# A change to a kernel

A Trainium2 kernel in Tile for eight cores. Each change is traced through the code before it is run; then its result is given, and at the end why.

## The inputs

From the reference program:

~~~python
kernel_name = 'mk_prb_d1_jaxref_r4_65530d'
_drawn_inputs = setup_float32
def setup_float32(seed: int=0):
    np.random.seed(seed)
    _w = jnp.asarray
    def _L0_attn_setup():
        import jax, jax.numpy as jnp
        import numpy as np
        B, S, D_MODEL, N_HEADS = (2, 512, 512, 16)
        HEAD_DIM = D_MODEL // N_HEADS
        ROPE_BASE = 10000.0
        def _rope_cos_sin(seq_len, head_dim, dtype):
            inv_freq = 1.0 / ROPE_BASE ** (jnp.arange(0, head_dim, 2, dtype=jnp.float32) / head_dim)
            t = jnp.arange(seq_len, dtype=jnp.float32)
            freqs = jnp.outer(t, inv_freq)
            emb = jnp.concatenate([freqs, freqs], axis=-1)
            return (jnp.cos(emb).astype(dtype), jnp.sin(emb).astype(dtype))
        def _rotate_half(x):
            half = x.shape[-1] // 2
            return jnp.concatenate([-x[..., half:], x[..., :half]], axis=-1)
        def _apply_rope(q, k):
            cos, sin = _rope_cos_sin(q.shape[2], q.shape[3], q.dtype)
            cos = cos[None, None]
            sin = sin[None, None]
            q = q * cos + _rotate_half(q) * sin
            k = k * cos + _rotate_half(k) * sin
            return (q, k)
        key = jax.random.key(0)
        kx, kq, kk, kv, ko = jax.random.split(key, 5)
        s = 1.0 / np.sqrt(D_MODEL)
        return {'x': jax.random.normal(kx, (B, S, D_MODEL), dtype=jnp.float32), 'Wq': jax.random.normal(kq, (D_MODEL, D_MODEL), dtype=jnp.float32) * s, 'Wk': jax.random.normal(kk, (D_MODEL, D_MODEL), dtype=jnp.float32) * s, 'Wv': jax.random.normal(kv, (D_MODEL, D_MODEL), dtype=jnp.float32) * s, 'Wo': jax.random.normal(ko, (D_MODEL, D_MODEL), dtype=jnp.float32) * s}
    _L0_attn_in = _L0_attn_setup()
    def _L0_ffn_setup():
        import jax, jax.numpy as jnp
        import numpy as np
        NUM_EXPERTS_PER_TOK = 2
        key = jax.random.key(0)
        k1, k2, k3, k4 = jax.random.split(key, 4)
        B, S, D, O, E = (4, 512, 512, 512, 8)
        x = jax.random.normal(k1, (B, S, D), dtype=jnp.float32)
        gate_w = jax.random.normal(k2, (E, D), dtype=jnp.float32) * (1.0 / np.sqrt(D))
        expert_w = jax.random.normal(k3, (E, O, D), dtype=jnp.float32) * (1.0 / np.sqrt(D))
        expert_b = jax.random.normal(k4, (E, O), dtype=jnp.float32) * 0.01
        return {'x': x, 'gate_w': gate_w, 'expert_w': expert_w, 'expert_b': expert_b}
    _L0_ffn_in = _L0_ffn_setup()
    _d = {'L0_attn_x': _L0_attn_in['x'], 'L0_attn_Wq': _L0_attn_in['Wq'], 'L0_attn_Wk': _L0_attn_in['Wk'], 'L0_attn_Wv': _L0_attn_in['Wv'], 'L0_attn_Wo': _L0_attn_in['Wo'], 'L0_ffn_gate_w': _L0_ffn_in['gate_w'], 'L0_ffn_expert_w': _L0_ffn_in['expert_w'], 'L0_ffn_expert_b': _L0_ffn_in['expert_b']}
    _x0 = _d['L0_attn_x']
    _d['L0_attn_x'] = jax.random.normal(jax.random.fold_in(jax.random.key(0), 1), (8, 512, 512), dtype=_x0.dtype)
    del _x0
    return _d
def setup_float32(seed=0):
    import zlib
    import numpy as np
    out = dict(_drawn_inputs(seed))
    spreads = {}
    factors = {'L0_ffn_expert_b': 8.0}
    for name, (base, spread) in spreads.items():
        noise = np.random.default_rng([zlib.crc32(name.encode()), seed]).standard_normal(out[name].shape)
        drawn = base * np.exp(spread * noise) if base else spread * noise
        out[name] = jnp.asarray(drawn.astype(out[name].dtype))
    for name, factor in factors.items():
        out[name] = (out[name] * factor).astype(out[name].dtype)
    return out
def setup_inputs():
    return {k: jnp.asarray(v).astype(jnp.bfloat16) for k, v in setup_float32(0).items()}
~~~

## The kernel

This version passes the check below.

~~~python
import numpy as np
from concourse import mybir
from concourse.libnrt import (
    PhysicalAddress,
    get_dma_mask_from_physical,
    logical_to_physical_core_id,
)
DT = mybir.dt
BF = DT.bfloat16
FH = DT.float16
F32 = DT.float32
I32 = DT.int32
U16 = DT.uint16
AF = mybir.ActivationFunctionType
ALU = mybir.AluOpType
ET = mybir.EngineType
AX = mybir.AxisListType
S, D, H, HD, E = 512, 512, 16, 32, 8
NT = S // 128
def input_shard_spec():
    return {"L0_attn_x": (("core_a", "core_b", "hbm"), None, None)}
def _rope_tables():
    import ml_dtypes
    inv = 1.0 / 10000.0 ** (np.arange(0, HD, 2, dtype=np.float32) / HD)
    fr = np.outer(np.arange(S, dtype=np.float32), inv)
    emb = np.concatenate([fr, fr], axis=-1).T
    t = np.concatenate([np.tile(np.cos(emb), (4, 1)), np.tile(np.sin(emb), (4, 1))], axis=1)
    return t.astype(ml_dtypes.bfloat16)
def _mats():
    import ml_dtypes
    perm = np.zeros((128, 128), np.float32)
    for q in range(4):
        for o in range(32):
            if o < 16:
                perm[32 * q + o + 16, 32 * q + o] = -1.0
            else:
                perm[32 * q + o - 16, 32 * q + o] = 1.0
    ident = np.eye(128, dtype=np.float32)
    before = np.triu(np.ones((128, 128), np.float32), 1)
    ones = np.ones((128, 128), np.float32)
    return np.concatenate([ident, perm, before, ones], axis=1).astype(ml_dtypes.bfloat16)
def _consts():
    import ml_dtypes
    sel = np.zeros((128, 8, 128), np.float32)
    for e in range(8):
        sel[e, e, :] = 1.0
    io8 = np.tile(np.arange(8, dtype=np.float32), (128, 1))
    t = np.concatenate([_rope_tables().astype(np.float32), sel.reshape(128, 1024), io8], axis=1)
    return t.astype(ml_dtypes.bfloat16)
def kernel(tc, ins, outs):
    nc = tc.nc
    x_d = ins["L0_attn_x"]
    out = outs[0]
    v, sc, g, pe = nc.vector, nc.scalar, nc.gpsimd, nc.tensor
    d_mats = nc.inline_tensor(_mats())
    d_cst = nc.inline_tensor(_consts())
    scale = 1.0 / float(np.sqrt(np.float32(HD)))
    with (
        tc.sbuf_pool(name="sb", bufs=1) as sb,
        tc.sbuf_pool(name="wk", bufs=3) as wk,
        tc.psum_pool(name="pss", bufs=2) as pss,
        tc.psum_pool(name="psm", bufs=2) as psm,
        tc.psum_pool(name="pso", bufs=2) as pso,
    ):
        every = sb.tile([128, E, NT, D], BF, name="every")
        x = sb.tile([128, NT, D], BF, name="x")
        xr = x_d[0].rearrange("(t p) d -> p t d", p=128)
        mats = sb.tile([128, 512], BF, name="mats")
        cst = sb.tile([128, 2056], BF, name="cst")
        gw = sb.tile([8, D], BF, name="gw")
        eb = sb.tile([8, D], BF, name="eb")
        wT = {}
        xT = sb.tile([128, 4, S], BF, name="xT")
        def load(k, src):
            wT[k] = sb.tile([128, 4, 512], BF, name="w" + str(k))
            nc.sync.dma_start_transpose(out=wT[k][:], in_=src)
        sc.preload_act_table_set("natural_log_exp_and_others")
        nc.sync.dma_start(out=x[:, 0:1], in_=xr[:, 0:1])
        nc.scalar.dma_start(out=x[:, 1:2], in_=xr[:, 1:2])
        nc.sync.dma_start(out=x[:, 2:3], in_=xr[:, 2:3])
        nc.scalar.dma_start(out=x[:, 3:4], in_=xr[:, 3:4])
        nc.scalar.dma_start(out=mats[:], in_=d_mats[:, :])
        load("Wq", ins["L0_attn_Wq"][:, :])
        load("Wk", ins["L0_attn_Wk"][:, :])
        nc.sync.dma_start(out=cst[:], in_=d_cst[:, :])
        nc.sync.dma_start(out=gw[:], in_=ins["L0_ffn_gate_w"][:, :])
        nc.sync.dma_start_transpose(out=xT[:], in_=x_d[0])
        load("Wv", ins["L0_attn_Wv"][:, :])
        nc.sync.dma_start(out=eb[:], in_=ins["L0_ffn_expert_b"][:, :])
        for e in range(E):
            load(e, ins["L0_ffn_expert_w"][e])
            if e == 4:
                load("Wo", ins["L0_attn_Wo"][:, :])
        cos, sin = cst[:, 0:512], cst[:, 512:1024]
        sel = cst[0:8, 1024:2048].rearrange("p (e m) -> p e m", e=8)
        io8 = cst[:, 2048:2056]
        idn, perm, before, ones = (mats[:, 128 * k : 128 * k + 128] for k in range(4))
        warm = sb.tile([128, 512], BF, name="warm")
        v.memset(warm[:].bitcast(F32), 0.0)
        pw = pso.tile([128, S], F32, name="pw", tag="o")
        for k in range(14):
            pe.matmul(pw[:], lhsT=warm[:, 0:128], rhs=warm[:], start=True, stop=True)
        eps = sb.tile([128, 1], F32, name="eps")
        v.memset(eps[:], 1e-5)
        onef = sb.tile([128, 128], F32, name="onef")
        g.memset(onef[:], 1.0)
        xnT = sb.tile([128, 4, S], BF, name="xnT")
        st = sb.tile([128, NT, 6], F32, name="st")
        mv = sb.tile([128, NT, 2], F32, name="mv")
        rs = sb.tile([128, NT], F32, name="rs")
        nm = sb.tile([128, NT], F32, name="nm")
        for t in range(NT):
            v.bn_stats(st[:, t, :], x[:, t, :])
            v.bn_aggr(mv[:, t, :], st[:, t, :])
            sc.activation(rs[:, t : t + 1], mv[:, t, 1:2], AF.Ln, bias=eps[:])
            sc.activation(rs[:, t : t + 1], rs[:, t : t + 1], AF.Exp, scale=-0.5)
            xn = wk.tile([128, D], BF, name="xn")
            v.tensor_scalar(xn[:], x[:, t, :], mv[:, t, 0:1], rs[:, t : t + 1], op0=ALU.subtract, op1=ALU.mult)
            tp = psm.tile([128, 4, 128], BF, name="tp", tag="m")
            for d in range(4):
                pe.transpose(tp[:, d, :], xn[:, d * 128 : d * 128 + 128], idn)
            sc.activation(xnT[:, :, t * 128 : t * 128 + 128], tp[:], AF.Copy)
        v.tensor_scalar(nm[:], mv[:, :, 0], -1.0, None, op0=ALU.mult)
        qk = sb.tile([128, 4, 2, S], BF, name="qk")
        for z, w in enumerate((wT["Wq"], wT["Wk"])):
            for oo in range(2):
                pq = pss.tile([128, 2, S], F32, name="pq", tag="s")
                for b in range(2):
                    for d in range(4):
                        c0 = (2 * oo + b) * 128
                        pe.matmul(pq[:, b, :], lhsT=w[:, d, c0 : c0 + 128], rhs=xnT[:, d, :], start=d == 0, stop=d == 3)
                for b in range(2):
                    qs = wk.tile([128, S], BF, name="qs")
                    sc.activation(qs[:], pq[:, b], AF.Copy)
                    t1 = wk.tile([128, S], BF, name="t1")
                    t2 = wk.tile([128, S], BF, name="t2")
                    v.tensor_tensor(t2[:], qs[:], sin, op=ALU.mult)
                    g.tensor_tensor(t1[:], qs[:], cos, op=ALU.mult)
                    pr = pso.tile([128, S], F32, name="pr", tag="o")
                    pe.matmul(pr[:], lhsT=perm, rhs=t2[:], start=True, stop=True)
                    v.tensor_tensor(qk[:, 2 * oo + b, z], pr[:], t1[:], op=ALU.add)
        gT = sb.tile([128, 4, 8], BF, name="gT")
        tg = psm.tile([128, 4, 8], BF, name="tg", tag="m")
        for d in range(4):
            pe.transpose(tg[:, d, :], gw[:, d * 128 : d * 128 + 128], idn[0:8, 0:8])
        v.tensor_copy(gT[:], tg[:])
        pl = psm.tile([128, NT + 1, E], F32, name="pl", tag="m")
        for d in range(4):
            pe.matmul(pl[:, NT, :], lhsT=ones, rhs=gT[:, d, :], start=d == 0, stop=d == 3)
        for t in range(NT):
            for d in range(4):
                pe.matmul(pl[:, t, :], lhsT=xT[:, d, t * 128 : t * 128 + 128], rhs=gT[:, d, :], start=d == 0, stop=d == 3)
        gs = sb.tile([128, E], F32, name="gs")
        v.tensor_copy(gs[:], pl[:, NT, :])
        L = sb.tile([128, NT, E], F32, name="L")
        top = sb.tile([128, NT, 8], F32, name="top")
        ti = sb.tile([128, NT, 8], U16, name="ti")
        for t in range(NT):
            v.scalar_tensor_tensor(L[:, t, :], gs[:], nm[:, t : t + 1], pl[:, t, :], op0=ALU.mult, op1=ALU.add)
            v.max(top[:, t, :], L[:, t, :])
            v.max_index(ti[:, t, :], top[:, t, :], L[:, t, :])
        shp = [128, NT, E]
        w12 = sb.tile([128, 2, NT], F32, name="w12")
        e2 = sb.tile([128, NT], F32, name="e2")
        v.tensor_tensor(e2[:], top[:, :, 1], top[:, :, 0], op=ALU.subtract)
        v.tensor_tensor(e2[:], e2[:], rs[:], op=ALU.mult)
        sc.activation(e2[:], e2[:], AF.Exp)
        v.tensor_scalar(w12[:, 0], e2[:], 1.0, None, op0=ALU.add)
        v.reciprocal(w12[:, 0], w12[:, 0])
        v.tensor_tensor(w12[:, 1], e2[:], w12[:, 0], op=ALU.mult)
        wg = sb.tile([128, NT, E], BF, name="wg")
        oh = sb.tile([128, 2, NT, E], F32, name="oh")
        for k in range(2):
            v.tensor_tensor(oh[:, k], io8[:, None, :].to_broadcast(shp), ti[:, :, k : k + 1].to_broadcast(shp), op=ALU.is_equal)
            v.tensor_tensor(oh[:, k], oh[:, k], w12[:, k, :, None].to_broadcast(shp), op=ALU.mult)
        v.tensor_tensor(wg[:], oh[:, 0], oh[:, 1], op=ALU.add)
        wgT = sb.tile([8, S], BF, name="wgT")
        tw = psm.tile([8, S], BF, name="tw", tag="m")
        for t in range(NT):
            pe.transpose(tw[:, t * 128 : t * 128 + 128], wg[:, t, :], idn)
        v.tensor_copy(wgT[:], tw[:])
        V = sb.tile([128, NT, H, HD + 1], BF, name="V")
        g.memset(V[:, :, :, HD : HD + 1], 1.0)
        for t in range(NT):
            pv = psm.tile([128, D], F32, name="pv", tag="m")
            for d in range(4):
                pe.matmul(pv[:], lhsT=xnT[:, d, t * 128 : t * 128 + 128], rhs=wT["Wv"][:, d, :], start=d == 0, stop=d == 3)
            sc.activation(V[:, t, :, 0:HD], pv[:].rearrange("p (h d) -> p h d", d=HD), AF.Copy)
        xs = []
        for e in range(E):
            pb = pso.tile([128, S], F32, name="pb", tag="o")
            pe.matmul(pb[:], lhsT=sel[:, e, :], rhs=wgT[:], start=True, stop=True)
            wb = wk.tile([128, S], BF, name="wb")
            sc.activation(wb[:], pb[:], AF.Copy)
            xe = sb.tile([128, 4, S], BF, name="xe%d" % e)
            eng = g if e in (2, 5, 7) else v
            eng.tensor_tensor(xe[:], xnT[:], wb[:, None, :].to_broadcast([128, 4, S]), op=ALU.mult)
            xs.append(xe)
        for t in range(NT):
            g.memset(every[:, :, t].bitcast(F32), 0.0)
        mine = sb.tile([128, NT, D], BF, name="mine")
        sums = sb.tile([128, NT, H], F32, name="sums")
        aTs = sb.tile([128, NT, 4, 128], BF, name="aTs")
        def transposed(i, at):
            tpa = psm.tile([128, 4, 128], BF, name="tpa", tag="m")
            atf = at[:].rearrange("p h d -> p (h d)")
            for d in range(4):
                pe.transpose(tpa[:, d, :], atf[:, d * 128 : d * 128 + 128], idn)
            v.tensor_copy(aTs[:, i], tpa[:])
        def attention(i):
            n = (i + 1) * 128
            at = wk.tile([128, H, HD], BF, name="at")
            for z in range(2):
                av = psm.tile([128, 8, HD + 1], F32, name="av", tag="m")
                for hp in range(4 * z, 4 * z + 4):
                    o, r = hp // 2, hp % 2
                    ps = pss.tile([128, 2, 512], F32, name="ps", tag="s")
                    for j in range(i + 1):
                        for hh in range(2):
                            p0 = 32 * (2 * r + hh)
                            pe.matmul(
                                ps[:, hh, j * 128 : j * 128 + 128],
                                lhsT=qk[p0 : p0 + 32, o, 1, j * 128 : j * 128 + 128],
                                rhs=qk[p0 : p0 + 32, o, 0, i * 128 : i * 128 + 128],
                                start=True,
                                stop=True,
                                tile_position=(p0, 0),
                            )
                    pT = wk.tile([128, 2, 512], BF, name="pT")
                    sc.activation(pT[:, :, 0:n], ps[:, :, 0:n], AF.Exp, scale=scale)
                    g.affine_select(
                        out=pT[:, :, i * 128 : n],
                        in_=pT[:, :, i * 128 : n],
                        pattern=[[0, 2], [1, 128]],
                        compare_op=ALU.is_ge,
                        fill=0.0,
                        base=0,
                        channel_multiplier=-1,
                    )
                    for hh in range(2):
                        h = 2 * hp + hh
                        for j in range(i + 1):
                            pe.matmul(
                                av[:, h % 8, :],
                                lhsT=pT[:, hh, j * 128 : j * 128 + 128],
                                rhs=V[:, j, h, :],
                                start=j == 0,
                                stop=j == i,
                            )
                sm = sums[:, i, 8 * z : 8 * z + 8]
                v.tensor_copy(sm[:, :, None], av[:, :, HD : HD + 1])
                rc = wk.tile([128, 8], F32, name="rc")
                v.reciprocal(rc[:], sm)
                v.tensor_tensor(at[:, 8 * z : 8 * z + 8, :], av[:, :, 0:HD], rc[:, :, None].to_broadcast([128, 8, HD]), op=ALU.mult)
            transposed(i, at)
        def safe_attention(i):
            n = (i + 1) * 128
            at = wk.tile([128, H, HD], BF, name="at")
            for h in range(H):
                o, p0 = h // 4, 32 * (h % 4)
                ps = pss.tile([128, 2, 512], F32, name="ps", tag="s")
                pe.matmul(
                    ps[:, 0, 0:n],
                    lhsT=qk[p0 : p0 + 32, o, 0, i * 128 : i * 128 + 128],
                    rhs=qk[p0 : p0 + 32, o, 1, 0:n],
                    start=True,
                    stop=True,
                    tile_position=(p0, 0),
                )
                sf = wk.tile([128, 512], F32, name="sf")
                sc.activation(sf[:, 0:n], ps[:, 0, 0:n], AF.Copy, scale=scale)
                g.affine_select(
                    out=sf[:, i * 128 : n],
                    in_=sf[:, i * 128 : n],
                    pattern=[[-1, 128]],
                    compare_op=ALU.is_ge,
                    fill=-3.0e38,
                    base=0,
                    channel_multiplier=1,
                )
                mx = wk.tile([128, 1], F32, name="mx")
                v.reduce_max(mx[:], sf[:, 0:n], axis=AX.X)
                v.tensor_scalar(sf[:, 0:n], sf[:, 0:n], mx[:], None, op0=ALU.subtract)
                P = wk.tile([128, 512], BF, name="P")
                sc.activation(P[:, 0:n], sf[:, 0:n], AF.Exp)
                tpp = psm.tile([128, 4, 128], BF, name="tpp", tag="m")
                for j in range(i + 1):
                    pe.transpose(tpp[:, j, :], P[:, j * 128 : j * 128 + 128], idn)
                PT = wk.tile([128, 4, 128], BF, name="PT")
                v.tensor_copy(PT[:, 0 : i + 1], tpp[:, 0 : i + 1])
                av = psm.tile([128, 8, HD + 1], F32, name="av", tag="m")
                for j in range(i + 1):
                    pe.matmul(av[:, 0, :], lhsT=PT[:, j, :], rhs=V[:, j, h, :], start=j == 0, stop=j == i)
                rc = wk.tile([128, 8], F32, name="rc")
                v.reciprocal(rc[:, 0:1], av[:, 0, HD : HD + 1])
                v.tensor_scalar(at[:, h, :], av[:, 0, 0:HD], rc[:, 0:1], None, op0=ALU.mult)
            transposed(i, at)
        def project(i, c0, c1):
            po = pso.tile([128, D], F32, name="po", tag="o")
            tsl = slice(i * 128, i * 128 + 128)
            for e in range(E):
                for d in range(4):
                    pe.matmul(po[:, c0:c1], lhsT=xs[e][:, d, tsl], rhs=wT[e][:, d, c0:c1], start=e == 0 and d == 0, stop=False)
            pe.matmul(po[:, c0:c1], lhsT=wgT[:, tsl], rhs=eb[:, c0:c1], start=False, stop=False)
            for d in range(4):
                pe.matmul(po[:, c0:c1], lhsT=aTs[:, i, d, :], rhs=wT["Wo"][:, d, c0:c1], start=False, stop=d == 3)
            v.tensor_tensor(mine[:, i, c0:c1], po[:, c0:c1], x[:, i, c0:c1], op=ALU.add)
        def send(cc, k, i, c0, c1):
            recv = cc.sems[k]
            for arm in tc.SwitchCoreId([ET.Pool], n=128):
                r = arm.logical % 8
                base = arm.logical - r
                phys = [logical_to_physical_core_id(base + q, arm.node_id_4) for q in range(8)]
                if r == 0:
                    if k == 0:
                        cc.wait_entry_barrier(synchronizes=[every[:]])
                    inc = sum(bin(get_dma_mask_from_physical(phys[q], phys[0])).count("1") for q in range(1, 8))
                    cc.wait_inc(recv, inc, acquire=[every[:, :, i, c0:c1]])
                else:
                    pa = PhysicalAddress.from_phys(phys[0])
                    cc.remote_dma(
                        every[:, r, i, c0:c1],
                        mine[:, i, c0:c1],
                        remote_sem=recv,
                        pid=pa.pnc,
                        routing_id=pa.rid,
                        dma_engine_mask=get_dma_mask_from_physical(phys[r], phys[0]),
                    )
            o_i = out[:, i * 128 : i * 128 + 128, c0:c1].rearrange("b p d -> p b d")
            nc.sync.dma_start(out=o_i[:, 0], in_=mine[:, i, c0:c1])
            nc.sync.dma_start(out=o_i[:, 1:8], in_=every[:, 1:8, i, c0:c1])
        group = [list(range(8))]
        flag = sb.tile([128, 1], F32, name="flag")
        flags = sb.tile([128, 8, 1], F32, name="flags")
        ri = sb.tile([128, 1], I32, name="ri")
        def check():
            ok = sb.tile([128, NT * H], F32, name="ok")
            oks = sb.tile([128, 1], F32, name="oks")
            sf = sums[:].rearrange("p t h -> p (t h)")
            v.tensor_scalar(ok[:], sf, 1e-25, None, op0=ALU.is_ge)
            v.scalar_tensor_tensor(ok[:], sf, 1e25, ok[:], op0=ALU.is_le, op1=ALU.mult)
            v.reduce_sum(oks[:], ok[:], axis=AX.X)
            pc = psm.tile([128, 1], F32, name="pc", tag="m")
            pe.matmul(pc[:], lhsT=onef[:], rhs=oks[:], start=True, stop=True)
            v.tensor_scalar(flag[:], pc[:], float(128 * NT * H) - 0.5, None, op0=ALU.is_lt)
        with tc.collective(replica_groups=group, shared_outs=[every[:], flags[:]], sems=NT + 2) as cc:
            attention(0)
            attention(1)
            project(0, 0, 512)
            send(cc, 0, 0, 0, 512)
            attention(2)
            project(1, 0, 512)
            send(cc, 1, 1, 0, 512)
            attention(3)
            check()
            project(2, 0, 512)
            send(cc, 2, 2, 0, 512)
            cc.remote_dma_broadcast_einops(flags[:], flag[:], remote_sem=cc.sems[NT + 1], repeat="R p f -> S p R f")
            cc.wait_inc(cc.sems[NT + 1], 16, acquire=[flags[:]])
            v.reduce_sum(flag[:], flags[:].rearrange("p r f -> p (r f)"), axis=AX.X)
            v.tensor_copy(ri[:], flag[:])
            project(3, 0, 256)
            send(cc, 3, 3, 0, 256)
            project(3, 256, 512)
            send(cc, 4, 3, 256, 512)
        rv = nc.values_load(ri[0:1, 0:1], min_val=0, max_val=8)
        with tc.If(rv > 0):
            for i in range(NT):
                safe_attention(i)
                project(i, 0, 512)
            with tc.collective(replica_groups=group, shared_outs=[every[:]], sems=1) as cc2:
                cc2.remote_dma_broadcast_einops(every[:], mine[:], remote_sem=cc2.sems[0], repeat="R p t d -> S p R t d")
                cc2.wait_inc(cc2.sems[0], 16, acquire=[every[:]])
            nc.sync.dma_start(out=out.rearrange("b (t p) d -> p b t d", p=128), in_=every[:])
~~~

## The check

Each version is built for the chip and then run in the instruction-level simulator with its race detector on. The run must end, and the outputs must be finite and agree with the reference within bounds. A version can fail by a data race, a semaphore race, a deadlock, NaN or inf, wrong values, a read of memory that it has not written, or a refusal by the build. The simulator fills memory that was never written with NaN and refuses most reads of bytes that still belong to an earlier tile. Tile gives a tile its slot at its first write; tiles of one tag take their slots in the order in which the code first writes them, while other ready work may be reordered; a deadlock over slots is found when the kernel is built. The race detector takes semaphore waits and drains, with what follows from them, as order. Queue order serves between TensorE's matmuls and transposes, except in the row-tile case below; on another engine it does not order a compute instruction's write after an earlier compute instruction's read, whatever the distance. It also counts as data races, when nothing orders them, two engines on one PSUM bank and 32-partition quadrant, reads included; two matmuls from different row tiles of one tiling mode into one bank and quadrant; and two Pool instructions in which different Q7 cores both read or both write the same 16 partitions, the cores being counted from each operand's start partition. A wait on an engine's compute instruction covers its earlier compute instructions. Most reads of SBUF or PSUM bytes last written under another tensor's name are refused, padding included.

## Change 1, to the kernel above

~~~diff
--- before.py
+++ after.py
@@ -81,10 +81,10 @@
         nc.scalar.dma_start(out=x[:, 3:4], in_=xr[:, 3:4])
         nc.scalar.dma_start(out=mats[:], in_=d_mats[:, :])
         load("Wq", ins["L0_attn_Wq"][:, :])
-        load("Wk", ins["L0_attn_Wk"][:, :])
         nc.sync.dma_start(out=cst[:], in_=d_cst[:, :])
         nc.sync.dma_start(out=gw[:], in_=ins["L0_ffn_gate_w"][:, :])
         nc.sync.dma_start_transpose(out=xT[:], in_=x_d[0])
+        load("Wk", ins["L0_attn_Wk"][:, :])
         load("Wv", ins["L0_attn_Wv"][:, :])
         nc.sync.dma_start(out=eb[:], in_=ins["L0_ffn_expert_b"][:, :])
         for e in range(E):
@@ -100,6 +100,8 @@
         pw = pso.tile([128, S], F32, name="pw", tag="o")
         for k in range(14):
             pe.matmul(pw[:], lhsT=warm[:, 0:128], rhs=warm[:], start=True, stop=True)
+        for t in range(NT):
+            g.memset(every[:, :, t].bitcast(F32), 0.0)
         eps = sb.tile([128, 1], F32, name="eps")
         v.memset(eps[:], 1e-5)
         onef = sb.tile([128, 128], F32, name="onef")
@@ -114,6 +116,7 @@
             v.bn_aggr(mv[:, t, :], st[:, t, :])
             sc.activation(rs[:, t : t + 1], mv[:, t, 1:2], AF.Ln, bias=eps[:])
             sc.activation(rs[:, t : t + 1], rs[:, t : t + 1], AF.Exp, scale=-0.5)
+        for t in range(NT):
             xn = wk.tile([128, D], BF, name="xn")
             v.tensor_scalar(xn[:], x[:, t, :], mv[:, t, 0:1], rs[:, t : t + 1], op0=ALU.subtract, op1=ALU.mult)
             tp = psm.tile([128, 4, 128], BF, name="tp", tag="m")
@@ -121,83 +124,84 @@
                 pe.transpose(tp[:, d, :], xn[:, d * 128 : d * 128 + 128], idn)
             sc.activation(xnT[:, :, t * 128 : t * 128 + 128], tp[:], AF.Copy)
         v.tensor_scalar(nm[:], mv[:, :, 0], -1.0, None, op0=ALU.mult)
-        qk = sb.tile([128, 4, 2, S], BF, name="qk")
-        for z, w in enumerate((wT["Wq"], wT["Wk"])):
-            for oo in range(2):
-                pq = pss.tile([128, 2, S], F32, name="pq", tag="s")
-                for b in range(2):
-                    for d in range(4):
-                        c0 = (2 * oo + b) * 128
-                        pe.matmul(pq[:, b, :], lhsT=w[:, d, c0 : c0 + 128], rhs=xnT[:, d, :], start=d == 0, stop=d == 3)
-                for b in range(2):
-                    qs = wk.tile([128, S], BF, name="qs")
-                    sc.activation(qs[:], pq[:, b], AF.Copy)
-                    t1 = wk.tile([128, S], BF, name="t1")
-                    t2 = wk.tile([128, S], BF, name="t2")
-                    v.tensor_tensor(t2[:], qs[:], sin, op=ALU.mult)
-                    g.tensor_tensor(t1[:], qs[:], cos, op=ALU.mult)
-                    pr = pso.tile([128, S], F32, name="pr", tag="o")
-                    pe.matmul(pr[:], lhsT=perm, rhs=t2[:], start=True, stop=True)
-                    v.tensor_tensor(qk[:, 2 * oo + b, z], pr[:], t1[:], op=ALU.add)
         gT = sb.tile([128, 4, 8], BF, name="gT")
-        tg = psm.tile([128, 4, 8], BF, name="tg", tag="m")
-        for d in range(4):
-            pe.transpose(tg[:, d, :], gw[:, d * 128 : d * 128 + 128], idn[0:8, 0:8])
-        v.tensor_copy(gT[:], tg[:])
-        pl = psm.tile([128, NT + 1, E], F32, name="pl", tag="m")
-        for d in range(4):
-            pe.matmul(pl[:, NT, :], lhsT=ones, rhs=gT[:, d, :], start=d == 0, stop=d == 3)
-        for t in range(NT):
-            for d in range(4):
-                pe.matmul(pl[:, t, :], lhsT=xT[:, d, t * 128 : t * 128 + 128], rhs=gT[:, d, :], start=d == 0, stop=d == 3)
-        gs = sb.tile([128, E], F32, name="gs")
-        v.tensor_copy(gs[:], pl[:, NT, :])
+        shp = [128, NT, E]
         L = sb.tile([128, NT, E], F32, name="L")
         top = sb.tile([128, NT, 8], F32, name="top")
         ti = sb.tile([128, NT, 8], U16, name="ti")
-        for t in range(NT):
-            v.scalar_tensor_tensor(L[:, t, :], gs[:], nm[:, t : t + 1], pl[:, t, :], op0=ALU.mult, op1=ALU.add)
-            v.max(top[:, t, :], L[:, t, :])
-            v.max_index(ti[:, t, :], top[:, t, :], L[:, t, :])
-        shp = [128, NT, E]
         w12 = sb.tile([128, 2, NT], F32, name="w12")
         e2 = sb.tile([128, NT], F32, name="e2")
-        v.tensor_tensor(e2[:], top[:, :, 1], top[:, :, 0], op=ALU.subtract)
-        v.tensor_tensor(e2[:], e2[:], rs[:], op=ALU.mult)
-        sc.activation(e2[:], e2[:], AF.Exp)
-        v.tensor_scalar(w12[:, 0], e2[:], 1.0, None, op0=ALU.add)
-        v.reciprocal(w12[:, 0], w12[:, 0])
-        v.tensor_tensor(w12[:, 1], e2[:], w12[:, 0], op=ALU.mult)
+        gs = sb.tile([128, E], F32, name="gs")
         wg = sb.tile([128, NT, E], BF, name="wg")
         oh = sb.tile([128, 2, NT, E], F32, name="oh")
-        for k in range(2):
-            v.tensor_tensor(oh[:, k], io8[:, None, :].to_broadcast(shp), ti[:, :, k : k + 1].to_broadcast(shp), op=ALU.is_equal)
-            v.tensor_tensor(oh[:, k], oh[:, k], w12[:, k, :, None].to_broadcast(shp), op=ALU.mult)
-        v.tensor_tensor(wg[:], oh[:, 0], oh[:, 1], op=ALU.add)
         wgT = sb.tile([8, S], BF, name="wgT")
-        tw = psm.tile([8, S], BF, name="tw", tag="m")
-        for t in range(NT):
-            pe.transpose(tw[:, t * 128 : t * 128 + 128], wg[:, t, :], idn)
-        v.tensor_copy(wgT[:], tw[:])
-        V = sb.tile([128, NT, H, HD + 1], BF, name="V")
-        g.memset(V[:, :, :, HD : HD + 1], 1.0)
-        for t in range(NT):
-            pv = psm.tile([128, D], F32, name="pv", tag="m")
-            for d in range(4):
-                pe.matmul(pv[:], lhsT=xnT[:, d, t * 128 : t * 128 + 128], rhs=wT["Wv"][:, d, :], start=d == 0, stop=d == 3)
-            sc.activation(V[:, t, :, 0:HD], pv[:].rearrange("p (h d) -> p h d", d=HD), AF.Copy)
-        xs = []
-        for e in range(E):
-            pb = pso.tile([128, S], F32, name="pb", tag="o")
+        def gate_weights():
+            tg = psm.tile([128, 4, 8], BF, name="tg", tag="m")
+            for d in range(4):
+                pe.transpose(tg[:, d, :], gw[:, d * 128 : d * 128 + 128], idn[0:8, 0:8])
+            v.tensor_copy(gT[:], tg[:])
+        def gate():
+            pl = psm.tile([128, NT + 1, E], F32, name="pl", tag="m")
+            for d in range(4):
+                pe.matmul(pl[:, NT, :], lhsT=ones, rhs=gT[:, d, :], start=d == 0, stop=d == 3)
+            for t in range(NT):
+                for d in range(4):
+                    pe.matmul(pl[:, t, :], lhsT=xT[:, d, t * 128 : t * 128 + 128], rhs=gT[:, d, :], start=d == 0, stop=d == 3)
+            v.tensor_copy(gs[:], pl[:, NT, :])
+            for t in range(NT):
+                v.scalar_tensor_tensor(L[:, t, :], gs[:], nm[:, t : t + 1], pl[:, t, :], op0=ALU.mult, op1=ALU.add)
+                v.max(top[:, t, :], L[:, t, :])
+                v.max_index(ti[:, t, :], top[:, t, :], L[:, t, :])
+            v.tensor_tensor(e2[:], top[:, :, 1], top[:, :, 0], op=ALU.subtract)
+            v.tensor_tensor(e2[:], e2[:], rs[:], op=ALU.mult)
+            sc.activation(e2[:], e2[:], AF.Exp)
+            v.tensor_scalar(w12[:, 0], e2[:], 1.0, None, op0=ALU.add)
+            v.reciprocal(w12[:, 0], w12[:, 0])
+            v.tensor_tensor(w12[:, 1], e2[:], w12[:, 0], op=ALU.mult)
+            for k in range(2):
+                v.tensor_tensor(oh[:, k], io8[:, None, :].to_broadcast(shp), ti[:, :, k : k + 1].to_broadcast(shp), op=ALU.is_equal)
+                v.tensor_tensor(oh[:, k], oh[:, k], w12[:, k, :, None].to_broadcast(shp), op=ALU.mult)
+            v.tensor_tensor(wg[:], oh[:, 0], oh[:, 1], op=ALU.add)
+        def gate_transposed():
+            tw = psm.tile([8, S], BF, name="tw", tag="m")
+            for t in range(NT):
+                pe.transpose(tw[:, t * 128 : t * 128 + 128], wg[:, t, :], idn)
+            v.tensor_copy(wgT[:], tw[:])
+        xs = [sb.tile([128, 4, S], BF, name="xe%d" % e) for e in range(E)]
+        def scaled(e):
+            pb = psm.tile([128, S], F32, name="pb", tag="m")
             pe.matmul(pb[:], lhsT=sel[:, e, :], rhs=wgT[:], start=True, stop=True)
             wb = wk.tile([128, S], BF, name="wb")
             sc.activation(wb[:], pb[:], AF.Copy)
-            xe = sb.tile([128, 4, S], BF, name="xe%d" % e)
-            eng = g if e in (2, 5, 7) else v
-            eng.tensor_tensor(xe[:], xnT[:], wb[:, None, :].to_broadcast([128, 4, S]), op=ALU.mult)
-            xs.append(xe)
-        for t in range(NT):
-            g.memset(every[:, :, t].bitcast(F32), 0.0)
+            v.tensor_tensor(xs[e][:], xnT[:], wb[:, None, :].to_broadcast([128, 4, S]), op=ALU.mult)
+        qk = sb.tile([128, 4, 2, S], BF, name="qk")
+        t12 = {}
+        def qk_product(z, oo):
+            w = wT["Wk" if z else "Wq"]
+            pq = pss.tile([128, 2, S], F32, name="pq", tag="s")
+            for b in range(2):
+                for d in range(4):
+                    c0 = (2 * oo + b) * 128
+                    pe.matmul(pq[:, b, :], lhsT=w[:, d, c0 : c0 + 128], rhs=xnT[:, d, :], start=d == 0, stop=d == 3)
+                qs = wk.tile([128, S], BF, name="qs")
+                sc.activation(qs[:], pq[:, b], AF.Copy)
+                t1 = wk.tile([128, S], BF, name="t1")
+                t2 = wk.tile([128, S], BF, name="t2")
+                v.tensor_tensor(t2[:], qs[:], sin, op=ALU.mult)
+                g.tensor_tensor(t1[:], qs[:], cos, op=ALU.mult)
+                t12[z, 2 * oo + b] = t1, t2
+        def rotate(z, o):
+            t1, t2 = t12[z, o]
+            pr = pso.tile([128, S], F32, name="pr", tag="o")
+            pe.matmul(pr[:], lhsT=perm, rhs=t2[:], start=True, stop=True)
+            v.tensor_tensor(qk[:, o, z], pr[:], t1[:], op=ALU.add)
+        V = sb.tile([128, NT, H, HD + 1], BF, name="V")
+        g.memset(V[:, :, :, HD : HD + 1], 1.0)
+        def values(t):
+            pv = psm.tile([128, D], F32, name="pv", tag="m")
+            for d in range(4):
+                pe.matmul(pv[:], lhsT=xnT[:, d, t * 128 : t * 128 + 128], rhs=wT["Wv"][:, d, :], start=d == 0, stop=d == 3)
+            sc.activation(V[:, t, :, 0:HD], pv[:].rearrange("p (h d) -> p h d", d=HD), AF.Copy)
         mine = sb.tile([128, NT, D], BF, name="mine")
         sums = sb.tile([128, NT, H], F32, name="sums")
         aTs = sb.tile([128, NT, 4, 128], BF, name="aTs")
@@ -207,52 +211,57 @@
             for d in range(4):
                 pe.transpose(tpa[:, d, :], atf[:, d * 128 : d * 128 + 128], idn)
             v.tensor_copy(aTs[:, i], tpa[:])
-        def attention(i):
+        ats, avs, pTs = {}, {}, {}
+        def scores(i, hp):
             n = (i + 1) * 128
-            at = wk.tile([128, H, HD], BF, name="at")
-            for z in range(2):
-                av = psm.tile([128, 8, HD + 1], F32, name="av", tag="m")
-                for hp in range(4 * z, 4 * z + 4):
-                    o, r = hp // 2, hp % 2
-                    ps = pss.tile([128, 2, 512], F32, name="ps", tag="s")
-                    for j in range(i + 1):
-                        for hh in range(2):
-                            p0 = 32 * (2 * r + hh)
-                            pe.matmul(
-                                ps[:, hh, j * 128 : j * 128 + 128],
-                                lhsT=qk[p0 : p0 + 32, o, 1, j * 128 : j * 128 + 128],
-                                rhs=qk[p0 : p0 + 32, o, 0, i * 128 : i * 128 + 128],
-                                start=True,
-                                stop=True,
-                                tile_position=(p0, 0),
-                            )
-                    pT = wk.tile([128, 2, 512], BF, name="pT")
-                    sc.activation(pT[:, :, 0:n], ps[:, :, 0:n], AF.Exp, scale=scale)
-                    g.affine_select(
-                        out=pT[:, :, i * 128 : n],
-                        in_=pT[:, :, i * 128 : n],
-                        pattern=[[0, 2], [1, 128]],
-                        compare_op=ALU.is_ge,
-                        fill=0.0,
-                        base=0,
-                        channel_multiplier=-1,
+            o, r = hp // 2, hp % 2
+            ps = pss.tile([128, 2, 512], F32, name="ps", tag="s")
+            for j in range(i + 1):
+                for hh in range(2):
+                    p0 = 32 * (2 * r + hh)
+                    pe.matmul(
+                        ps[:, hh, j * 128 : j * 128 + 128],
+                        lhsT=qk[p0 : p0 + 32, o, 1, j * 128 : j * 128 + 128],
+                        rhs=qk[p0 : p0 + 32, o, 0, i * 128 : i * 128 + 128],
+                        start=True,
+                        stop=True,
+                        tile_position=(p0, 0),
                     )
-                    for hh in range(2):
-                        h = 2 * hp + hh
-                        for j in range(i + 1):
-                            pe.matmul(
-                                av[:, h % 8, :],
-                                lhsT=pT[:, hh, j * 128 : j * 128 + 128],
-                                rhs=V[:, j, h, :],
-                                start=j == 0,
-                                stop=j == i,
-                            )
+            pT = wk.tile([128, 2, 512], BF, name="pT")
+            sc.activation(pT[:, :, 0:n], ps[:, :, 0:n], AF.Exp, scale=scale)
+            g.affine_select(
+                out=pT[:, :, i * 128 : n],
+                in_=pT[:, :, i * 128 : n],
+                pattern=[[0, 2], [1, 128]],
+                compare_op=ALU.is_ge,
+                fill=0.0,
+                base=0,
+                channel_multiplier=-1,
+            )
+            pTs[i, hp] = pT
+        def mix(i, hp):
+            z, pT = hp // 4, pTs.pop((i, hp))
+            if hp == 0:
+                ats[i] = wk.tile([128, H, HD], BF, name="at")
+            if hp % 4 == 0:
+                avs[i, z] = psm.tile([128, 8, HD + 1], F32, name="av", tag="m")
+            av, at = avs[i, z], ats[i]
+            for hh in range(2):
+                h = 2 * hp + hh
+                for j in range(i + 1):
+                    pe.matmul(
+                        av[:, h % 8, :],
+                        lhsT=pT[:, hh, j * 128 : j * 128 + 128],
+                        rhs=V[:, j, h, :],
+                        start=j == 0,
+                        stop=j == i,
+                    )
+            if hp % 4 == 3:
                 sm = sums[:, i, 8 * z : 8 * z + 8]
                 v.tensor_copy(sm[:, :, None], av[:, :, HD : HD + 1])
                 rc = wk.tile([128, 8], F32, name="rc")
                 v.reciprocal(rc[:], sm)
                 v.tensor_tensor(at[:, 8 * z : 8 * z + 8, :], av[:, :, 0:HD], rc[:, :, None].to_broadcast([128, 8, HD]), op=ALU.mult)
-            transposed(i, at)
         def safe_attention(i):
             n = (i + 1) * 128
             at = wk.tile([128, H, HD], BF, name="at")
@@ -295,13 +304,21 @@
                 v.reciprocal(rc[:, 0:1], av[:, 0, HD : HD + 1])
                 v.tensor_scalar(at[:, h, :], av[:, 0, 0:HD], rc[:, 0:1], None, op0=ALU.mult)
             transposed(i, at)
-        def project(i, c0, c1):
-            po = pso.tile([128, D], F32, name="po", tag="o")
-            tsl = slice(i * 128, i * 128 + 128)
-            for e in range(E):
-                for d in range(4):
-                    pe.matmul(po[:, c0:c1], lhsT=xs[e][:, d, tsl], rhs=wT[e][:, d, c0:c1], start=e == 0 and d == 0, stop=False)
-            pe.matmul(po[:, c0:c1], lhsT=wgT[:, tsl], rhs=eb[:, c0:c1], start=False, stop=False)
+        pos = {}
+        def moe(e, i, c0, c1):
+            if e == 0:
+                pos[i, c0] = pso.tile([128, D], F32, name="po", tag="o")
+            for d in range(4):
+                pe.matmul(
+                    pos[i, c0][:, c0:c1],
+                    lhsT=xs[e][:, d, i * 128 : i * 128 + 128],
+                    rhs=wT[e][:, d, c0:c1],
+                    start=e == 0 and d == 0,
+                    stop=False,
+                )
+        def complete(i, c0, c1):
+            po = pos.pop((i, c0))
+            pe.matmul(po[:, c0:c1], lhsT=wgT[:, i * 128 : i * 128 + 128], rhs=eb[:, c0:c1], start=False, stop=False)
             for d in range(4):
                 pe.matmul(po[:, c0:c1], lhsT=aTs[:, i, d, :], rhs=wT["Wo"][:, d, c0:c1], start=False, stop=d == 3)
             v.tensor_tensor(mine[:, i, c0:c1], po[:, c0:c1], x[:, i, c0:c1], op=ALU.add)
@@ -344,30 +361,80 @@
             pe.matmul(pc[:], lhsT=onef[:], rhs=oks[:], start=True, stop=True)
             v.tensor_scalar(flag[:], pc[:], float(128 * NT * H) - 0.5, None, op0=ALU.is_lt)
         with tc.collective(replica_groups=group, shared_outs=[every[:], flags[:]], sems=NT + 2) as cc:
-            attention(0)
-            attention(1)
-            project(0, 0, 512)
-            send(cc, 0, 0, 0, 512)
-            attention(2)
-            project(1, 0, 512)
-            send(cc, 1, 1, 0, 512)
-            attention(3)
-            check()
-            project(2, 0, 512)
-            send(cc, 2, 2, 0, 512)
-            cc.remote_dma_broadcast_einops(flags[:], flag[:], remote_sem=cc.sems[NT + 1], repeat="R p f -> S p R f")
-            cc.wait_inc(cc.sems[NT + 1], 16, acquire=[flags[:]])
-            v.reduce_sum(flag[:], flags[:].rearrange("p r f -> p (r f)"), axis=AX.X)
-            v.tensor_copy(ri[:], flag[:])
-            project(3, 0, 256)
-            send(cc, 3, 3, 0, 256)
-            project(3, 256, 512)
-            send(cc, 4, 3, 256, 512)
+            with tc.manual_schedule(engines={ET.PE}):
+                gate_weights()
+                qk_product(0, 0)
+                qk_product(0, 1)
+                rotate(0, 0)
+                rotate(0, 1)
+                gate()
+                qk_product(1, 0)
+                rotate(0, 2)
+                rotate(0, 3)
+                qk_product(1, 1)
+                gate_transposed()
+                rotate(1, 0)
+                rotate(1, 1)
+                scaled(0)
+                scaled(1)
+                values(0)
+                scaled(2)
+                values(1)
+                rotate(1, 2)
+                rotate(1, 3)
+                scaled(3)
+                values(2)
+                scaled(4)
+                values(3)
+                scaled(5)
+                units = [(i, hp) for i in range(NT) for hp in range(8)]
+                fill = [(1, scaled, (6,)), (1, scaled, (7,))]
+                for e in range(E):
+                    fill += [(4, moe, (e, 0, 0, 512)), (4, moe, (e, 1, 0, 512))]
+                fill += [(5, complete, (0, 0, 512)), (0, send, (cc, 0, 0, 0, 512))]
+                fill += [(4, moe, (e, 2, 0, 512)) for e in range(4)]
+                fill += [(5, complete, (1, 0, 512)), (0, send, (cc, 1, 1, 0, 512))]
+                fill += [(4, moe, (e, 2, 0, 512)) for e in range(4, E)]
+                fill += [(2, moe, (e, 3, 0, 256)) for e in range(E)]
+                fill += [(5, complete, (2, 0, 512)), (0, send, (cc, 2, 2, 0, 512))]
+                rest = [(2, moe, (e, 3, 256, 512)) for e in range(E)]
+                total = float(sum(f[0] for f in fill))
+                done = 0.0
+                scores(*units[0])
+                scores(*units[1])
+                for u, (i, hp) in enumerate(units):
+                    while fill and done < total * (u + 1) / len(units):
+                        c, f, a = fill.pop(0)
+                        f(*a)
+                        done += c
+                    mix(i, hp)
+                    if u + 2 < len(units):
+                        scores(*units[u + 2])
+                    if hp == 1 and i > 0:
+                        transposed(i - 1, ats[i - 1])
+                for c, f, a in fill:
+                    f(*a)
+                check()
+                cc.remote_dma_broadcast_einops(flags[:], flag[:], remote_sem=cc.sems[NT + 1], repeat="R p f -> S p R f")
+                cc.wait_inc(cc.sems[NT + 1], 16, acquire=[flags[:]])
+                v.reduce_sum(flag[:], flags[:].rearrange("p r f -> p (r f)"), axis=AX.X)
+                v.tensor_copy(ri[:], flag[:])
+                for c, f, a in rest[0:5]:
+                    f(*a)
+                transposed(3, ats[3])
+                complete(3, 0, 256)
+                send(cc, 3, 3, 0, 256)
+                for c, f, a in rest[5:]:
+                    f(*a)
+                complete(3, 256, 512)
+                send(cc, 4, 3, 256, 512)
         rv = nc.values_load(ri[0:1, 0:1], min_val=0, max_val=8)
         with tc.If(rv > 0):
             for i in range(NT):
                 safe_attention(i)
-                project(i, 0, 512)
+                for e in range(E):
+                    moe(e, i, 0, 512)
+                complete(i, 0, 512)
             with tc.collective(replica_groups=group, shared_outs=[every[:]], sems=1) as cc2:
                 cc2.remote_dma_broadcast_einops(every[:], mine[:], remote_sem=cc2.sems[0], repeat="R p t d -> S p R t d")
                 cc2.wait_inc(cc2.sems[0], 16, acquire=[every[:]])
~~~

### Trace

1. Hunks in order.
   - Loads: `load("Wk", …)` moves behind the `cst`, `gw` and `xT` loads on the sync queue.
   - `g.memset(every[:, :, t].bitcast(F32), 0.0)` moves up, ahead of `eps`.
   - Layer norm: one loop becomes two (statistics; then `xn`, `tp`, `xnT`).
   - Gate, QKV and expert scaling become functions. `pb` moves from pool `pso` (tag "o") to `psm` (tag "m"), and all eight `xe` products run on `v`.
   - Attention splits into `scores` and `mix`, with dictionaries `pTs`, `avs`, `ats`. `project` splits into `moe` and `complete`, with dictionary `pos`.
   - The collective body now holds everything from `gate_weights()` on, inside `tc.manual_schedule(engines={ET.PE})`. The fallback calls `moe` and `complete`.

2. Loads and memsets. Every transposing load is still issued by `nc.sync`, so there is still one transposing stream. `wT["Wk"]` is first read in `qk_product(1, 0)`, through the tile that its load writes. `every` is written in full by the four memsets before the collective opens, under the same name; its readers are the output DMAs and its remote writers come later. Closed.

3. Layer norm. `mv[:, t]` and `rs[:, t]` are complete for all four t before the second loop. `xn` has 3 slots and `tp` 2; the fourth `xn` waits for the first one's four transposes, which need only `idn` and a "m" slot. `nm` is written before `gate` reads it. Closed.

4. PSUM space. `pss` has two slots of [128, 2, 512] F32, which is 4 banks. `psm` tag "m" has two banks and `pso` tag "o" two. That makes 8. `pb` is 2 KiB per partition, so it fits a "m" slot. SBUF gains no tile.

5. Can `t1`/`t2`, with 3 slots each, deadlock? `qk_product(0, 0)` and `qk_product(0, 1)` define four pairs before `rotate(0, 0)`. The fourth `t2` waits for the first one's reader, `pe.matmul(pr[:], lhsT=perm, rhs=t2[:], …)` of `rotate(0, 0)`. On PE that matmul comes right after the matmuls of `qk_product(0, 1)`, which need the second `pq` slot and no `t2`. It reads pair 1, already written, so it runs, and `t2` #4 follows. `t1` #4 on `g` waits for the `qk` add of `rotate(0, 0)` on `v`, which needs `pr` and `t1` #1. No cycle, even with `v` in code order.

6. The later pairs.
   - `qk_product(1, 0)` takes `pq` #3 in the slot of #1, freed by `qs` #1 and #2. `t2` #5 and #6 need `rotate(0, 1)` and `rotate(0, 2)`; the latter follows these products on PE and reads pair 3, already there.
   - `qk_product(1, 1)` takes the slot of `pq` #2, freed by `qs` #3 and #4; `qs` #4 needs only the readers of `qs` #1. `t2` #7 needs `rotate(0, 3)`, which is earlier on PE.
   - `t2` #8 needs `rotate(1, 0)`, after `gate_transposed()` on PE. Those transposes need `wg`, whose `v` and `sc` instructions stand earlier in the code, and a "m" slot. Nothing there needs pair 8. `pr` #5 needs only the add of `pr` #3.
   
   Closed.

7. Tag "m" up to the attention. After the four `tp`, first writes run `tg`, `pl`, `tw`, `pb0`, `pb1`, `pv0`, `pb2`, `pv1`, `pb3`, `pv2`, `pb4`, `pv3`, `pb5`. Each has its readers on `v` or `sc` before the next-but-one tile in code. `wb` has 3 slots, freed by `v` products that need only `xnT` and `wb`. Closed.

8. The fill loop by numbers. The costs are 2 + 64 + 5 + 16 + 5 + 16 + 16 + 5 = 129, so 4.03 per unit.
   - u=0: `scaled(6)`, `scaled(7)`, `moe(0, 0, …)`; done = 6. `po` for i=0 takes an "o" slot.
   - u=1: `moe(0, 1, …)`; the second `po` takes the other slot. All eight `pr` are behind on PE, so their adds free the slots.
   - u=16: limit 68.5, done 66, so `complete(0, …)`. `transposed(0, …)` ran at u=9 (i=1, hp=1). `aTs[:, 0]` is written.
   - u=17: `send` 0, then `moe(0, 2, …)` takes the slot that `complete(0)` frees through its add on `v`.
   - u=21: `complete(1, …)`; `transposed(1)` was at u=17. u=22: `send` 1.
   - u=26: `moe(0, 3, 0, 256)` takes the slot of `po` 1.
   - u=30: `complete(2, …)`; `transposed(2)` was at u=25. `send` 2 falls out after the loop.
   - `rest[0]` opens `pos[3, 256]` in the slot of `po` 2 while `pos[3, 0]` is open. Two slots suffice.
   
   `xs[6]` and `xs[7]` precede their first `moe`. Every `pop` finds its key.

9. `scores` and `mix`. Two `pT` are live at most (u+1, u+2), with 3 slots; `pT` u+3 waits for `mix(u)`, earlier on PE than its scores. `ps` u+2 waits for the exp of u, which `mix(u)` already needs. `avs[i, 0]` opens at hp=0 and closes at hp=3; `tpa` opens at hp=1 in the other "m" slot, once `av` of (i-1, 1) is evacuated, which `ats[i-1]` needs in any case. `avs[i, 1]` at hp=4 takes the slot of `tpa` after `v.tensor_copy(aTs[:, i], tpa[:])`. `pb6` and `pb7` precede `avs[0, 0]`. `ats[3]` reuses the slot of `ats[0]`, last read at u=9. No cycle.

10. Is accumulation broken by interleaving? The Trainium skill's PSUM page says that `first_mm` clears the bits of the whole bank in the quadrants it writes. `po` tiles open together are in different banks, and `moe` starts one only at `e == 0 and d == 0`. In `av` each head finishes its j loop before the next head's start, and later starts leave its data. `pl` columns are likewise sequential. The two `pq` halves are separate banks, so the copy of `pq[:, 0]` beside matmuls into half 1 shares no bank. Closed.

11. Row tiles. In `scores` hh=0 writes bank 0 and hh=1 bank 1, from row tiles 2r and 2r+1. Both heads of one unit thus stay in different banks, and reuse of a slot waits for the exp on `sc`. Moving `moe` matmuls in between touches tag "o" banks only. Closed.

12. Values. `qk` receives `pr + t1` for all eight (z, o): the calls name (0, 0..3) and (1, 0..3). `scores` reads `o = hp // 2` with z=1 as `lhsT` and z=0 as `rhs`, the same layout as before. `values(0..3)` and `scaled(0..7)` all occur. `mix` normalises at hp%4 == 3 after heads 8z to 8z+7. Each `po` gets 32 expert matmuls, the bias and four `Wo` matmuls, and stops at d == 3. Closed.

13. Collective. Semaphores 0 to 4 and `NT + 1` = 5 each keep a single use, within `sems=NT + 2`. Core 0's Pool waits in `send` k for cores 1 to 7, which reach `send` k without needing core 0 beyond the entry and, for `send` 3 and 4, the flag exchange. The flag exchange stands between `send` 2 and `send` 3 on every core alike, so no cross-core cycle shows. How the builder places the entry signals against the weight transposes and against a manual PE order is not printed, and no verdict rests on it.

14. Pool and `v` operands. `g` keeps `t1`, the memsets and `affine_select`, all in SBUF and starting at partition 0. The moved `xe` products on `v` read two SBUF inputs starting in quadrant 0. Closed.

15. Fallback. `moe(e, i, 0, 512)` for e = 0 to 7 and then `complete` reproduce `project`; `pos[i, 0]` is made anew at e == 0. `ats` and `avs` are not touched there. Closed.

16. Weighing. No fault was found. The riskiest new access is the fourth `t2` behind three slots under a fixed PE order; the matmul on `rhs=t2[:]` in `rotate(0, 0)`, next on PE and needing no later tile, closes it. What remains is the unprinted behaviour of the manual schedule inside the collective. The forecast is a pass.

Verdict before the run: it passes the check (chance of passing: 77 in 100).

### Result

The version passed the check.

## Why change 1 passed

A near version failed with a data race:

~~~text
concourse.bass_interp.WorkerRaceCondition: Worker process crashed during simulation: 1 (exit code 1)
Worker 1 raised bass_rust.RaceCondition: Multi-core race on every_111: prior op issued by core 0, current op issued by core 5 (detected on core 0)
WRITE(every_111) without proper synchronization with prior op WRITE(every_111) which is core 0 Pool instruction #19, but this WRITE is only synchronized with core 0 Pool instructions through #12.
Prior Instruction I-478 :  PL Memset wait:S[DMAHOSTGEN0_88]>=16 out=[dt.float32@every_111_set:[[8192, 128], [1024, 8], [1, 256]]] mode=Const constant=0  layer=timed_kernel
[cut]
~~~

From that version to this one:

~~~diff
--- before.py
+++ after.py
@@ -101,4 +101,6 @@
         for k in range(14):
             pe.matmul(pw[:], lhsT=warm[:, 0:128], rhs=warm[:], start=True, stop=True)
+        for t in range(NT):
+            g.memset(every[:, :, t].bitcast(F32), 0.0)
         eps = sb.tile([128, 1], F32, name="eps")
         v.memset(eps[:], 1e-5)
@@ -386,6 +388,4 @@
                 values(3)
                 scaled(5)
-                for t in range(NT):
-                    g.memset(every[:, :, t].bitcast(F32), 0.0)
                 units = [(i, hp) for i in range(NT) for hp in range(8)]
                 fill = [(1, scaled, (6,)), (1, scaled, (7,))]
~~~

The riskiest access is the remote write into `every` on core 0. Each other core pushes `every[:, r, i, c0:c1]` there, while core 0's Pool zeroes the same bytes with `g.memset(every[:, :, t].bitcast(F32), 0.0)`. The detector's rule, as the message shows, is that the remote write must be ordered after that memset by synchronization.

In the passing version the four memsets stand before `with tc.collective(…)`, right after the `warm` matmuls. The collective declares `shared_outs=[every[:], flags[:]]`, and core 0 calls `cc.wait_entry_barrier(synchronizes=[every[:]])`. The pass shows that with the memsets there the peers' remote writes are ordered after them.

The near version had the memsets inside the collective, after `scaled(5)`. Its message names I-478, a Pool Memset, as instruction #19 of core 0, while core 5's write "is only synchronized with core 0 Pool instructions through #12". The pattern `[8192, 128], [1024, 8], [1, 256]` matches `every[:, :, t]` viewed as F32. So what that write was ordered behind reached core 0's Pool work only through #12, ahead of this memset; that it was the entry signal is inferred. The diff between the two moves nothing but these memsets. How the builder places the entry signal is not printed.

No slot cycle arises either: the matmul on `rhs=t2[:]` in `rotate(0, 0)` needs only an already written pair and a free "o" slot for `pr`.

On a chip. No chip run of this version is shown, and a pass in the simulator leaves that open.

The trace in hindsight. The forecast was right, but the step nearest the real risk was thin. Step 2 closes `every` with "written in full by the four memsets before the collective opens"; that placement is what decided the case, yet the entry barrier was not tied to it. Step 13 left the entry signals open as unprinted, and the result settles that doubt for these memsets.

Step 13 is false where it says that core 0's Pool waits in `send` k for the other cores: `cc.wait_inc` there only declares the count and holds no engine, and it is the later output DMA reading `every[:, 1:8, i, c0:c1]` that waits for it. The finding that no cross-core cycle shows is not weakened by this. Recounted, the bank numbers of step 4 and the fill numbers of step 8 hold.

To carry over. When initialising writes to a buffer that peers write remotely are moved, check that they stand before the collective whose entry barrier names that buffer, as they do here.
